# A change to a kernel

A Trainium2 kernel in raw Bass. Each change is traced through the code before it is run; then its result is given, and at the end why.

## The inputs

The reference program's inputs, by name, type and shape:

~~~text
x: float32 [2, 1024, 256]
ctx_1024: float32 [2, 64, 256]
L0_attn_norm_w: float32 [256]
L0_attn_in_proj_w: float32 [1024, 256]
L0_attn_conv_w: float32 [512, 4]
L0_attn_conv_b: float32 [512]
L0_attn_x_proj_w: float32 [48, 512]
L0_attn_dt_proj_w: float32 [512, 16]
L0_attn_dt_proj_b: float32 [512]
L0_attn_A_log: float32 [512, 16]
L0_attn_D: float32 [512]
L0_attn_out_proj_w: float32 [256, 512]
L0_xattn_W_qa: float32 [8, 256, 256]
L0_xattn_b_qa: float32 [8, 256]
L0_xattn_W_ka: float32 [8, 256, 256]
L0_xattn_b_ka: float32 [8, 256]
L0_xattn_W_va: float32 [8, 256, 256]
L0_xattn_b_va: float32 [8, 256]
L0_xattn_W_qt: float32 [8, 256, 256]
L0_xattn_b_qt: float32 [8, 256]
L0_xattn_W_kt: float32 [8, 256, 256]
L0_xattn_b_kt: float32 [8, 256]
L0_xattn_W_vt: float32 [8, 256, 256]
L0_xattn_b_vt: float32 [8, 256]
L0_xattn_W_o: float32 [8, 256, 256]
L0_xattn_b_o: float32 [8, 256]
L0_xattn_W_ffn: float32 [8, 256, 256]
L0_xattn_b_ffn: float32 [8, 256]
L0_xattn_gamma: float32 [8, 256]
L0_xattn_beta: float32 [8, 256]
L0_xattn_gating_factor: float32 [8]
L0_ffn_gate_w: float32 [8, 256]
L0_ffn_w1: float32 [8, 256, 256]
L0_ffn_b1: float32 [8, 256]
L0_ffn_w2: float32 [8, 256, 256]
L0_ffn_b2: float32 [8, 256]
L0_ffn_w3: float32 [8, 256, 256]
L0_ffn_b3: float32 [8, 256]
L0_ffn_sw1: float32 [256, 256]
L0_ffn_sb1: float32 [256]
L0_ffn_sw2: float32 [256, 256]
L0_ffn_sb2: float32 [256]
L0_ffn_sw3: float32 [256, 256]
L0_ffn_sb3: float32 [256]
~~~

## The kernel

This version passes the check below. Parts that the changes do not touch are left out, as marked.

~~~python
from contextlib import ExitStack
import numpy as np
import concourse.bass as bass
from concourse import mybir
F32 = mybir.dt.float32
F32R = mybir.dt.float32r
I32 = mybir.dt.int32
U32 = mybir.dt.uint32
ALU = mybir.AluOpType
ACT = mybir.ActivationFunctionType
AX = mybir.AxisListType
P = 128
SEQS, SEQ = 2, 1024
DM = 256
KD = DM // P
DI = 2 * DM
Q = DI // P
NS = 16
RANK = 16
TAPS = 4
TC = 512
NT = TC // P
CHUNKS = SEQS * SEQ // TC
CPS = SEQ // TC
HEADS, HD = 8, 32
HB = HEADS // 2
CTX = 64
KEYS = 2 * CTX
EXPERTS = 8
ALL = EXPERTS + 1
WRING, CRING = 2, 2
HRING = 3
DRING = 3
EPS = 1e-5
LINEAR = 30.0
VEC = {}
_at = 0
for _name, _n in (("norm_w", KD), ("conv_w", Q * TAPS), ("conv_b", Q), ("dt_b", Q), ("skip", Q), ("A_log", Q * NS),
                  ("bq", HB), ("bk", HB), ("bk_swap", HB), ("gamma", KD), ("beta", KD),
                  ("b1", ALL * KD), ("b3", ALL * KD), ("gate", 1)):
    VEC[_name] = (_at, _at + _n)
    _at += _n
VECS = _at
T_X1T, T_Q, T_ROT, T_S, T_PT = 0, 1, 2, 3, 4
T_RES = T_PT + 2 * (NT - 1) + 4
T_LNT, T_FFN, T_X2, T_X2T, T_GATE, T_TOP = range(T_RES + 1, T_RES + 7)
T_EXP = T_TOP
T_OUT = T_EXP + 2 * ALL + 2
PRE_TICKS = 4
SCAN_TICKS = 2 * NS + 3
def schedule():
    tick = lambda t: [("early", t), ("mid", t), ("late", t)]
    steps = [("pre", 0)] + tick(0) + [("pre", 1), ("pre", 2)] + tick(1) + [("pre", 3)] + tick(2)
    steps += [("pre", 4), ("early", 3), ("mid", 3), ("pre", 5), ("late", 3), ("pre", 6)]
    for t in range(4, PRE_TICKS):
        steps += tick(t)
    for s in range(SCAN_TICKS):
        t = PRE_TICKS + s
        steps += [("early", t), ("sum", s), ("mid", t), ("scan", s), ("late", t)]
    post = [("post", k) for k in range(4)]
    for t in range(PRE_TICKS + SCAN_TICKS, T_OUT + 1):
        steps += [post.pop(0)] if len(post) > 1 else []
        steps += tick(t)
    return steps + post
SCHEDULE = schedule()
class Signal:
    def __init__(self, sem, per):
        self.sem, self.per = sem, per
    def at(self, j, k):
        return self.sem, j * self.per + k + 1
def is_first(j):
    return isinstance(j, int) and j == 0
def block_kernel(nc, x, w_in, w_out, w_xp, w_dt, w_q, w_k, w_ks, w_v, w_o, w_f, w_gate, w13, w2, b2, vecs, rows,
                 ctx_t, rope_q, rope_k, out):
    ctx = ExitStack()
    with ctx:
        def sb(name, shape, dt=F32):
            return ctx.enter_context(nc.sbuf_tensor(name, shape, dt))
        def signal(name, per):
            s = Signal(ctx.enter_context(nc.semaphore(name)), per)
            signals[name] = s
            return s
        signals = {}
        ps = ctx.enter_context(nc.psum_tensor("ps", [P, 8, 512], F32))
        win = sb("win", [P, KD, 2 * DI])
        wout = sb("wout", [P, Q, DM])
        wxp = sb("wxp", [P, Q, P])
        wdt = sb("wdt", [RANK, DI])
        wq = sb("wq", [P, KD, 2 * DM])
        wo = sb("wo", [P, KD, DM])
# ... lines 91 to 109 left out
        xn = sb("xn", [P, NT, DM])
        u = sb("u", [P, Q, TC])
        sz = sb("sz", [P, Q, TC])
        delta = sb("delta", [P, Q, TC])
# ... lines 114 to 120 left out
        ctok = sb("ctok", [P, NT, NS])
        rows_t = sb("rows_t", [P, TC])
        dtr, brow = rows_t[0:RANK, :], rows_t[32:32 + NS, :]
# ... lines 124 to 127 left out
        xnt = yacc[:, NT // 2:NT, :]
# ... lines 129 to 179 left out
        brow_dram = nc.dram_tensor("brow_dram", (NS, TC), F32, kind="Internal").ap()
        comb_dram = nc.dram_tensor("comb_dram", (ALL, TC), F32, kind="Internal").ap()
        def rope_part(s):
            return rope[:, s, :].rearrange("p (o t) -> p o t", o=1).to_broadcast([P, 2, TC])
        def col(name, i=0, n=1):
            a = VEC[name][0] + i
            return vec[:, a:a + n]
# ... lines 187 to 197 left out
        xnt_ps = signal("xnt_ps", KD)
# ... lines 199 to 202 left out
        sz_done = signal("sz_done", Q)
# ... lines 204 to 208 left out
        rows_done = signal("rows_done", 1)
        ct_ps = signal("ct_ps", 1)
        ctok_done = signal("ctok_done", 1)
# ... lines 212 to 217 left out
        delta_done = signal("delta_done", Q)
        v_done = signal("v_done", Q)
# ... lines 220 to 230 left out
        res_done = signal("res_done", NT)
# ... lines 232 to 275 left out
        comb_out = signal("comb_out", 16)
        cbc_in = [signal(f"cbc_in{s}", 16 * len(range(s, EXPERTS, CRING))) for s in range(CRING)]
        w13_in = [signal(f"w13_in{s}", 16 * len(range(s, 2 * ALL, HRING))) for s in range(HRING)]
        hi_done = signal("hi_done", 2 * ALL)
        lo_done = signal("lo_done", 2 * ALL)
        w2_in = [signal(f"w2_in{s}", 16 * len(range(s, ALL, WRING))) for s in range(WRING)]
        a_ps = signal("a_ps", 2 * ALL)
        b_ps = signal("b_ps", 2 * ALL)
        th_done = signal("th_done", 2 * ALL)
        ga_done = signal("ga_done", 2 * ALL)
        gac_done = signal("gac_done", 2 * EXPERTS)
        gm_done = signal("gm_done", 2 * ALL)
        hh_done = signal("hh_done", 2 * ALL)
        o_ps = signal("o_ps", 2 * ALL)
        xo_done = signal("xo_done", NT)
        fin_done = signal("fin_done", NT)
        out_store = signal("out_store", 16)
        block = ctx.enter_context(nc.Block())
        def streams(eng, mixer, second):
            def body(i, first, last):
                for kind, step in SCHEDULE:
                    if kind in ("early", "mid", "late"):
                        if not first:
                            second(i - 1, step, kind)
                    elif not last:
                        mixer(i, kind, step)
            body(0, True, False)
            with eng.Fori(1, CHUNKS, 1) as i:
                body(i, False, False)
            body(CHUNKS, False, True)
        @block.sync
        def _(sp):
            for dst, src in ((ctxt, ctx_t), (wk, w_k), (wks, w_ks), (wv, w_v)):
                sp.dma_start(dst, src.rearrange("(k p) n -> p k n", p=P)).then_inc(w_setup.sem, 16)
            sp.dma_start(ropek, rope_k.rearrange("a p n -> p a n")).then_inc(w_setup.sem, 16)
            sp.dma_start(row_v, rows[:, 0:2 * DM]).then_inc(w_setup.sem, 16)
            sp.dma_start(row[:, :, :].rearrange("o a n -> o (a n)"), rows[:, 2 * DM:4 * DM]).then_inc(w_setup.sem, 16)
            sp.dma_start(vec[:, :], vecs).then_inc(w_setup.sem, 16)
            sp.dma_start(win[:, :, :], w_in.rearrange("(k p) n -> p k n", p=P)).then_inc(w_mix.sem, 16)
            sp.dma_start(wxp[:, :, :], w_xp.rearrange("(k p) n -> p k n", p=P)).then_inc(w_mix.sem, 16)
            sp.dma_start(wdt[:, :], w_dt).then_inc(w_mix.sem, 16)
            sp.dma_start(wout[:, :, :], w_out.rearrange("(k p) n -> p k n", p=P)).then_inc(w_mix.sem, 16)
            for dst, src in ((wq, w_q), (wo, w_o), (wf, w_f), (wgate, w_gate)):
                sp.dma_start(dst[:, :, :], src.rearrange("(k p) n -> p k n", p=P)).then_inc(w_att.sem, 16)
            sp.dma_start(b2s[:, :], b2).then_inc(w_att.sem, 16)
            def load_bbc(j, pair):
                if pair >= 2:
                    sp.wait_ge(*dbu_done.at(j, 2 * (2 * pair - 2)))
                sp.dma_start(bbc[:, pair % 2, :, :].rearrange("p a t -> p (a t)"),
                             brow_dram[2 * pair:2 * pair + 2, :].rearrange("a t -> (a t)").partition_broadcast(P)
                             ).then_inc(bbc_in[pair % 2].sem, 16)
            def mixer(j, kind, n):
                if kind == "pre" and n == 3:
                    sp.wait_ge(*res_done.at(j, 0))
                    sp.dma_start(xt[:, :, :], x[bass.ds(j, 1)].rearrange("a t p d -> p (a t) d")
                                 ).then_inc(xt_in.sem, 16)
                if kind == "pre" and n == 4:
                    sp.wait_ge(*rows_done.at(j, 1))
                    sp.dma_start(brow_dram, brow).then_inc(brow_out.sem, 16)
                    sp.wait_ge(*brow_out.at(j, 16))
                    load_bbc(j, 0)
                    load_bbc(j, 1)
                if kind == "scan" and n % 4 == 3 and (n + 5) // 4 < NS // 2:
                    load_bbc(j, (n + 5) // 4)
            def load_half(j, c):
                if c >= HRING:
                    sp.wait_ge(*lo_done.at(j, c - HRING + 1))
                else:
                    sp.wait_ge(*lo_done.at(j, 0))
                sp.dma_start(w13s[:, c % HRING, :, :, :].rearrange("p s k n -> p (s k n)"), w13[c]
                             ).then_inc(w13_in[c % HRING].sem, 16)
            def load_second(j, e):
                if e >= WRING:
                    sp.wait_ge(*o_ps.at(j, 2 * (e - WRING) + 2))
                else:
                    sp.wait_ge(*o_ps.at(j, 0))
                sp.dma_start(w2s[:, e % WRING, :], w2[e]).then_inc(w2_in[e % WRING].sem, 16)
            def load_comb(j, e):
                g = e - 1
                if g >= CRING:
                    sp.wait_ge(*gac_done.at(j, 2 * (g - CRING) + 2))
                sp.dma_start(cbc[:, g % CRING, :], comb_dram[e, :].partition_broadcast(P)
                             ).then_inc(cbc_in[g % CRING].sem, 16)
            def second(j, t, part):
                if part != "late":
                    return
                if t == 0:
                    sp.wait_ge(*q_done.at(j, 0))
                    sp.dma_start(rope[:, :, :], rope_q[bass.ds(j, 1)].rearrange("c a p t -> p (c a) t")
                                 ).then_inc(rope_in.sem, 16)
                if t == T_Q:
                    for s in range(2):
                        b = slice(2 * s, 2 * s + 2)
                        sp.wait_ge(*q_rows.at(j, 2 * s + 2))
                        sp.dma_start(qs[0:P:2, b, :], qr[1:P:2, b, :]).then_inc(qs_in[s].sem, 16)
                        sp.dma_start(qs[1:P:2, b, :], qr[0:P:2, b, :]).then_inc(qs_in[s].sem, 16)
                if t == T_LNT:
                    for c in range(HRING):
                        load_half(j, c)
                    for e in range(WRING):
                        load_second(j, e)
                if t == T_TOP:
                    sp.wait_ge(*combt_done.at(j, 1))
                    sp.dma_start(comb_dram, combt[0:ALL, :]).then_inc(comb_out.sem, 16)
                    sp.wait_ge(*comb_out.at(j, 16))
                    for e in range(1, CRING + 1):
                        load_comb(j, e)
                c = t - T_EXP + 1 + HRING
                if HRING <= c < 2 * ALL:
                    load_half(j, c)
                e, odd = divmod(t - T_EXP - 2, 2)
                if 0 <= e < ALL and odd == 0:
                    if 1 <= e and e + CRING < ALL:
                        load_comb(j, e + CRING)
                if 0 <= e < ALL and odd == 1 and e + WRING < ALL:
                    load_second(j, e + WRING)
                if t == T_OUT:
                    sp.wait_ge(*fin_done.at(j, NT))
                    sp.dma_start(out[bass.ds(j, 1)].rearrange("a t p d -> p (a t) d"), xa[:, :, :]
                                 ).then_inc(out_store.sem, 16)
            streams(sp, mixer, second)
            sp.wait_ge(*out_store.at(CHUNKS, 0))
        @block.gpsimd
        def _(pool):
# ... lines 400 to 405 left out
            for c in range(CHUNKS):
                pool.memset(keep[:, c:c + 1], 0.0 if c % CPS == 0 else 1.0).then_inc(consts.sem, 1)
            pool.memset(kblk[:, :, :], 0.0).then_inc(consts.sem, 1)
            pool.memset(vx[:, :, :], 1.0).then_inc(consts.sem, 1)
# ... lines 410 to 414 left out
            pool.affine_select(out=ident[:, :], in_=ident[:, :], compare_op=ALU.not_equal, fill=1.0,
                               base=0, pattern=[[-1, P]], channel_multiplier=1).then_inc(ident_set.sem, 1)
            def mixer(j, kind, n):
                if kind == "pre" and n == 0:
                    pool.wait_ge(*ms_done.at(j, 1))
                    if is_first(j):
                        pool.wait_ge(consts.sem, 7 + CHUNKS)
                    pool.tensor_tensor(rms[:, :], ms[:, :], power[:, :], ALU.pow).then_inc(rms_done.sem, 1)
                if kind == "scan":
                    if n == 0:
                        inputs(j, 0)
                    if n + 1 < 2 * NS:
                        inputs(j, n + 1)
                if kind == "post" and n == 2:
                    rstd_of(j, "x1")
            def inputs(j, i):
                n, h = divmod(i, 2)
                pool.wait_ge(*bbc_in[n // 2 % 2].at(j, 16 * (n // 4 + 1)))
                if i == 0:
                    pool.wait_ge(*v_done.at(j, Q))
                pool.wait_ge(*scan_done.at(j, max(0, 2 * (i - DRING) + 2)))
                pool.tensor_tensor(dbu[:, i % DRING, :, :], v[:, 2 * h:2 * h + 2, :],
                                   bbc[:, n // 2 % 2, n % 2, :].rearrange("p (o t) -> p o t", o=1)
                                   .to_broadcast([P, 2, TC]), ALU.mult).then_inc(dbu_done.sem, 1)
            def rstd_of(j, k):
                pool.wait_ge(*norm[k]["ve"].at(j, 1))
                pool.tensor_tensor(rstd[k][:, :], ve[k][:, :], power[:, :], ALU.pow
                                   ).then_inc(norm[k]["rstd"].sem, 1)
            def second(j, t, part):
                if part == "mid":
                    return
                if part == "early":
                    if t == T_ROT:
                        for s in range(2):
                            b = slice(2 * s, 2 * s + 2)
                            pool.wait_ge(*qs_in[s].at(j, 32))
                            pool.tensor_tensor(qs[:, b, :], qs[:, b, :], rope_part(1), ALU.mult
                                               ).then_inc(sin_done.sem, 1)
                    if t in (T_RES, T_X2):
                        rstd_of(j, "xl" if t == T_RES else "x2")
                    c = t - T_EXP + 1
                    if 0 <= c < 2 * ALL:
                        pool.wait_ge(*hi_done.at(j, c + 1))
                        pool.tensor_tensor(w13_lo[:, c % HRING, :, :, :].bitcast(F32R), w13s[:, c % HRING, :, :, :],
                                           w13_hi[:, c % HRING, :, :, :], ALU.subtract).then_inc(lo_done.sem, 1)
                    c = t - T_EXP - 1
                    if 2 <= c < 2 * ALL:
                        g, ib = divmod(c - 2, 2)
                        pool.wait_ge(*ga_done.at(j, c + 1))
                        pool.wait_ge(*cbc_in[g % CRING].at(j, 16 * (g // CRING + 1)))
                        pool.wait_ge(*gm_done.at(j, c - 1))
                        pool.tensor_tensor(gac[:, ib, :], ga[:, ib, :], cbc[:, g % CRING, :], ALU.mult
                                           ).then_inc(gac_done.sem, 1)
                    return
                if t == T_OUT:
                    rstd_of(j, "xo")
            streams(pool, mixer, second)
        @block.scalar
        def _(act):
            act.preload_act_table(ACT.Exp)
            act.wait_ge(w_setup.sem, 8 * 16)
            act.activation(neg_a[:, :], col("A_log", 0, Q * NS), ACT.Exp).then_inc(setup_act.sem, 1)
            act.activation(ratio[:, 0:1], col("gate"), ACT.Exp, scale=-1.0).then_inc(setup_act.sem, 1)
            def mixer(j, kind, n):
                if kind == "pre" and n == 0:
                    act.wait_ge(*xz_ps.at(j, 0))
                    act.dma_start(xn[:, :, :], x[bass.ds(j, 1)].rearrange("a t p d -> p (a t) d")
                                  ).then_inc(x_in.sem, 16)
                    act.wait_ge(*x_in.at(j, 16))
                    for t in range(NT):
                        last = act.activation(dbu[:, 0, t // 2, t % 2 * DM:(t % 2 + 1) * DM], xn[:, t, :], ACT.Square, accum_out=ssq[:, t:t + 1])
                    last.then_inc(sq_done.sem, 1)
                if kind == "pre" and n == 1:
                    for k in range(KD):
                        act.wait_ge(*xnt_ps.at(j, k + 1))
                        act.activation(xnt[:, k, :], ps[:, 2 + k, :], ACT.Copy, scale=col("norm_w", k)
                                       ).then_inc(xnt_done.sem, 1)
                if kind == "pre" and n == 2:
                    act.wait_ge(*yd_done.at(j, 0))
                    for q in range(Q):
                        convolution_start(j, q)
                if kind == "pre" and n == 3:
                    act.wait_ge(*yg_done.at(j, 0))
                    for pair in range(Q // 2):
                        for q in (2 * pair, 2 * pair + 1):
                            act.wait_ge(*xz_ps.at(j, Q + q + 1))
                            act.activation(sz[:, q, :], ps[:, q, :], ACT.Silu).then_inc(sz_done.sem, 1)
                        for q in (2 * pair, 2 * pair + 1):
                            act.wait_ge(*conv_done.at(j, pair * 2 * (TAPS - 1) + 2 * (TAPS - 2) + q % 2 + 1))
                            act.activation(u[:, q, :], u[:, q, :], ACT.Silu).then_inc(u_done.sem, 1)
                if kind == "pre" and n == 4:
                    act.wait_ge(*xp_ps.at(j, 1))
                    act.wait_ge(*brow_out.at(j, 0))
                    act.activation(rows_t[:, :], ps[:, 2, :], ACT.Copy).then_inc(rows_done.sem, 1)
                if kind == "pre" and n == 6:
                    for q in range(Q):
                        act.wait_ge(*ymin_done.at(j, q + 1))
                        act.activation(delta[:, q, :], delta[:, q, :], ACT.Exp).then_inc(exp_done.sem, 1)
                    for q in range(Q):
                        act.wait_ge(*exp_done.at(j, q + 1))
                        act.activation(delta[:, q, :], delta[:, q, :], ACT.Ln, bias=1.0).then_inc(ln_done.sem, 1)
                if kind == "scan":
                    for unit in range(2 * n + 2 if n else 0, min(2 * n + 4, NS * Q)):
                        if unit == 0:
                            act.wait_ge(*delta_done.at(j, Q))
                        m, q = divmod(unit, Q)
                        act.wait_ge(*scan_done.at(j, max(0, unit - 1)))
                        act.activation(ps[:, unit % 2, :], delta[:, q, :], ACT.Exp,
                                       scale=neg_a[:, q * NS + m:q * NS + m + 1]).then_inc(da_done.sem, 1)
                    m = n // 2 - 1
                    if n % 2 == 0 and 0 <= m < NS:
                        act.wait_ge(*scan_done.at(j, Q * (m + 1)))
                        act.activation(carry[:, m, :], hs[:, m % 2, :, TC - 1], ACT.Copy).then_inc(carry_done.sem, 1)
            def convolution_start(j, q):
                act.wait_ge(*xz_ps.at(j, q + 1))
                act.activation(xi[:, q, TAPS - 1:TAPS - 1 + TC], ps[:, q, :], ACT.Copy).then_inc(xi_done.sem, 1)
                act.activation(u[:, q, :], ps[:, q, :], ACT.Identity, scale=col("conv_w", q * TAPS + TAPS - 1),
                               bias=col("conv_b", q)).then_inc(tap_done.sem, 1)
            def second(j, t, part):
                if part == "mid":
                    return
                if part == "late":
                    if t == T_Q:
                        act.wait_ge(*o_ps.at(j, 0))
                        for b in range(HB):
                            act.wait_ge(*q_ps.at(j, b + 1))
                            act.activation(qr[:, b, :], ps[:, 4 + b, :], ACT.Identity, bias=col("bq", b)
                                           ).then_inc(q_rows.sem, 1)
                    if t == T_X1T:
                        for k in range(KD):
                            act.wait_ge(*x1t_ps.at(j, k + 1))
                            act.activation(x1t[:, k, :], ps[:, 4 + k, :], ACT.Copy).then_inc(x1t_done.sem, 1)
                    if t == T_TOP:
                        act.wait_ge(*ls_done.at(j, 1))
                        act.activation(el[:, :, :], ls[:, :, :], ACT.Exp).then_inc(el_done.sem, 1)
                        act.wait_ge(*combt_ps.at(j, 1))
                        act.wait_ge(*comb_out.at(j, 0))
                        act.activation(combt[:, :], ps[0:ALL, 7, :], ACT.Copy).then_inc(combt_done.sem, 1)
                    return
                for tile in range(NT):
# ... lines 555 to 572 left out
                if t == T_FFN:
                    for k in range(KD):
                        act.wait_ge(*xlt_ps.at(j, k + 1))
                        act.activation(x1t[:, k, :], ps[:, 4 + k, :], ACT.Identity, scale=col("gamma", k),
                                       bias=col("beta", k)).then_inc(xlt_done.sem, 1)
                if t == T_GATE:
                    for k in range(KD):
                        act.wait_ge(*x2t_ps.at(j, k + 1))
                        act.activation(x2_hi[:, k, :].bitcast(F32R), ps[:, 4 + k, :], ACT.Copy).then_inc(x2hi_done.sem, 1)
                c = t - T_EXP + 1
                if 0 <= c < 2 * ALL:
# ... lines 584 to 588 left out
                if 0 <= c < 2 * ALL:
# ... lines 590 to 592 left out
                    act.wait_ge(*gm_done.at(j, max(0, c - 1)))
                    act.activation(ga[:, ib, :], ps[:, 4, :], ACT.Identity, scale=0.5, bias=bias
                                   ).then_inc(ga_done.sem, 1)
                    act.activation(th[:, ib, :], ps[:, 4, :], ACT.Tanh, scale=0.5, bias=bias
                                   ).then_inc(th_done.sem, 1)
            streams(act, mixer, second)
        @block.tensor
        def _(pe):
# ... lines 601 to 614 left out
                    last = pe.matmul(o, ones[0:1, 0:CTX], row_v[:, a * DM:(a + 1) * DM], start=False, stop=True)
            last.then_inc(setup_pe.sem, 1)
            def transposes(bank, src, tiles, sig):
                for t in range(tiles):
                    last = pe.transpose(ps[:, bank, t * P:(t + 1) * P], src(t), ident[:, :])
                last.then_inc(sig.sem, 1)
            def mixer(j, kind, n):
                if kind == "pre" and n == 1:
                    if is_first(j):
                        pe.wait_ge(ident_set.sem, 1)
                        pe.wait_ge(w_mix.sem, 4 * 16)
                        pe.wait_ge(w_att.sem, 5 * 16)
                        pe.wait_ge(kv_done.sem, 2)
                        pe.wait_ge(gate_split.sem, 2)
                    pe.wait_ge(*xn_done.at(j, 1))
                    pe.wait_ge(*res_done.at(j, 0))
                    for k in range(KD):
                        transposes(2 + k, lambda t: xn[:, t, k * P:(k + 1) * P], NT, xnt_ps)
                if kind == "pre" and n == 2:
                    pe.wait_ge(*xnt_done.at(j, KD))
                    for m in range(Q):
                        input_block(j, m)
                if kind == "pre" and n == 3:
                    for m in range(Q, 2 * Q):
                        pe.wait_ge(*tap_done.at(j, m - Q + 1))
                        input_block(j, m)
                if kind == "pre" and n == 4:
                    pe.wait_ge(*sz_done.at(j, Q))
                    for q in range(Q):
                        pe.wait_ge(*u_done.at(j, q + 1))
                        last = pe.matmul(ps[:, 2, :], wxp[:, q, :], u[:, q, :], start=(q == 0), stop=(q == Q - 1))
                    last.then_inc(xp_ps.sem, 1)
                if kind == "pre" and n == 5:
                    pe.wait_ge(*rows_done.at(j, 1))
                    transposes(3, lambda t: rows_t[:, t * P:(t + 1) * P], NT, ct_ps)
                    for q in range(Q):
                        if q == 2:
                            pe.wait_ge(*ctok_done.at(j, 1))
                        pe.matmul(ps[:, (1 + q) % 4, :], wdt[:, q * P:(q + 1) * P], dtr,
                                  start=True, stop=True).then_inc(dp_ps.sem, 1)
                if kind == "scan" and 2 <= n < 2 * NS + 2:
                    state_rows(j, *divmod(n - 2, 2))
                if kind == "post" and n == 0:
                    for t in range(NT):
                        pe.wait_ge(*y_done.at(j, (NS - 1) * NT + t + 1))
                    for q in range(Q):
                        transposes(q, lambda t: yacc[:, t, q * P:(q + 1) * P], NT, yt_ps)
                if kind == "post" and n == 2:
                    for t in range(NT):
                        for q in range(Q):
                            if t == 0:
                                pe.wait_ge(*yg_done.at(j, q + 1))
                            last = pe.matmul(ps[:, 2 + t // 2, t % 2 * DM:(t % 2 + 1) * DM], v[:, q, t * P:(t + 1) * P],
                                             wout[:, q, :], start=(q == 0), stop=(q == Q - 1))
                        last.then_inc(out_ps.sem, 1)
            def input_block(j, m):
                for k in range(KD):
                    last = pe.matmul(ps[:, m % Q, :], win[:, k, m * P:(m + 1) * P], xnt[:, k, :],
                                     start=(k == 0), stop=(k == KD - 1))
                last.then_inc(xz_ps.sem, 1)
            def state_rows(j, n, half):
                for t in range(2 * half, 2 * half + 2):
                    pe.wait_ge(*scan_done.at(j, Q * (n + 1)))
                    pe.wait_ge(*y_done.at(j, max(0, n * NT + t - 1)))
                    transposes(2 + t % 2, lambda q: hs[:, n % 2, q, t * P:(t + 1) * P], Q, ht_ps)
            def second(j, t, part):
                if part == "early":
                    second_early(j, t)
                if part == "late":
                    second_late(j, t)
            def second_early(j, t):
                if t == T_X1T:
                    pe.wait_ge(*x1_done.at(j, NT))
                    pe.wait_ge(*xo_done.at(j, 0))
                    pe.wait_ge(*hh_done.at(j, 0))
                    for k in range(KD):
                        transposes(4 + k, lambda t: x1[:, t, k * P:(k + 1) * P], NT, x1t_ps)
                if t == T_Q:
                    pe.wait_ge(*x1t_done.at(j, KD))
                    for b in range(HB):
                        for k in range(KD):
                            last = pe.matmul(ps[:, 4 + b, :], wq[:, k, b * P:(b + 1) * P], x1t[:, k, :],
                                             start=(k == 0), stop=(k == KD - 1))
                        last.then_inc(q_ps.sem, 1)
                for tile in range(NT):
                    if t == T_S + 2 * tile:
                        pe.wait_ge(*q_done.at(j, 2))
                        if tile:
                            pe.wait_ge(*p_done.at(j, tile))
                        if tile >= 2:
                            pe.wait_ge(*ont_done.at(j, tile - 1))
                        for b in range(HB):
                            last = pe.matmul(ps[:, 4 + b // 2, b % 2 * 2 * KEYS:(b % 2 + 1) * 2 * KEYS],
                                             qr[:, b, tile * P:(tile + 1) * P],
                                             kblk[:, bass.ds(j // CPS, 1), b * 2 * KEYS:(b + 1) * 2 * KEYS]
# ... lines 710 to 720 left out
            def gate_rows(j, c, s, sig):
                products(ps[:, 4 + s, :], lambda w, k: w[:, c % HRING, s, k, :], (w13_hi, w13_lo),
                         lambda x, k: x[:, k, :], (x2_hi, x2_lo)).then_inc(sig.sem, 1)
            def products(o, left, ls, right, rs):
                terms = [(ls[0], rs[0]), (ls[1], rs[0]), (ls[0], rs[1])]
                for i, (l, r) in enumerate(terms):
                    for k in range(KD):
                        last = pe.matmul(o, left(l, k).bitcast(F32R), right(r, k).bitcast(F32R),
                                         start=(i == 0 and k == 0), stop=(i == len(terms) - 1 and k == KD - 1))
                return last
            def second_late(j, t):
# ... lines 732 to 804 left out
            def out_cols(tile):
                return ps[:, 6 + tile // 2, tile % 2 * DM:(tile % 2 + 1) * DM]
            streams(pe, mixer, second)
        @block.vector
        def _(dve):
            dve.wait_ge(w_setup.sem, 8 * 16)
            dve.wait_ge(iota_set.sem, 1)
            dve.tensor_copy(iota8[:, :], iota_i[:, :]).then_inc(setup_dve.sem, 1)
            dve.tensor_scalar(half_b1[:, :], col("b1", 0, ALL * KD), 0.5, None, ALU.mult).then_inc(setup_dve.sem, 1)
            dve.wait_ge(setup_act.sem, 2)
            dve.tensor_scalar(neg_a[:, :], neg_a[:, :], -1.0, None, ALU.mult).then_inc(setup_dve.sem, 1)
            dve.tensor_scalar(ratio[:, 1:2], ratio[:, 0:1], 1.0, None, ALU.add).then_inc(setup_dve.sem, 1)
            dve.wait_ge(setup_dve.sem, 4)
# ... lines 818 to 828 left out
            for s in range(SEQS):
                for g in range(4):
# ... lines 831 to 833 left out
                    if g % 2:
                        last = dve.tensor_scalar(o, i, ratio[r, 2:3], None, ALU.mult)
                    else:
                        last = dve.tensor_copy(o, i)
            last.then_inc(kv_done.sem, 1)
# ... lines 839 to 848 left out
            def mixer(j, kind, n):
                if kind == "pre" and n == 0:
                    dve.wait_ge(*sq_done.at(j, 1))
                    dve.tensor_scalar(ms[:, :], ssq[:, :], 1.0 / DM, EPS, ALU.mult, ALU.add).then_inc(ms_done.sem, 1)
                    dve.wait_ge(*hist_out.at(j, 0))
                    dve.wait_ge(*ht_ps.at(j, 0))
                    dve.wait_ge(*carry_done.at(j, 0))
                    dve.tensor_scalar(xi[:, :, 0:TAPS - 1], hist[:, :, :], keep[:, bass.ds(j, 1)], None, ALU.mult
                                      ).then_inc(hist_in.sem, 1)
                    dve.tensor_scalar(carry[:, :, :], carry[:, :, :], keep[:, bass.ds(j, 1)], None, ALU.mult
                                      ).then_inc(carry_kept.sem, 1)
                if kind == "pre" and n == 1:
                    dve.wait_ge(*rms_done.at(j, 1))
                    for t in range(NT):
                        last = dve.tensor_scalar(xn[:, t, :], xn[:, t, :], rms[:, t:t + 1], None, ALU.mult)
                    last.then_inc(xn_done.sem, 1)
                if kind == "pre" and n == 2:
                    convolution(j, 0)
                    convolution(j, 1)
                    dve.tensor_copy(hist[:, :, :], xi[:, :, TC:TC + TAPS - 1]).then_inc(hist_out.sem, 1)
                if kind == "pre" and n == 5:
                    dve.wait_ge(*ct_ps.at(j, 1))
                    dve.tensor_copy(ctok[:, :, :], ps[:, 3, :].rearrange("p (t n) -> p t n", t=NT)[:, :, 64:64 + NS]
                                    ).then_inc(ctok_done.sem, 1)
                    for q in range(Q):
                        dve.wait_ge(*dp_ps.at(j, q + 1))
                        dve.tensor_scalar(delta[:, q, :], ps[:, (1 + q) % 4, :], col("dt_b", q), LINEAR,
                                          ALU.add, ALU.min).then_inc(ymin_done.sem, 1)
                if kind == "pre" and n == 6:
                    for q in range(Q):
                        dve.wait_ge(*ln_done.at(j, q + 1))
                        dve.scalar_tensor_tensor(out=delta[:, q, :], in0=ps[:, (1 + q) % 4, :], scalar=col("dt_b", q),
                                                 in1=delta[:, q, :], op0=ALU.add, op1=ALU.max
                                                 ).then_inc(delta_done.sem, 1)
                    for q in range(Q):
                        dve.wait_ge(*delta_done.at(j, q + 1))
                        dve.tensor_tensor(v[:, q, :], delta[:, q, :], u[:, q, :], ALU.mult).then_inc(v_done.sem, 1)
                if kind == "sum" and 3 <= n < 2 * NS + 3:
                    sum_states(j, *divmod(n - 3, 2))
                if kind == "scan":
                    for unit in range(2 * n, min(2 * n + 2, NS * Q)):
                        m, q = divmod(unit, Q)
                        if unit == 0:
                            dve.wait_ge(*carry_kept.at(j, 1))
                        dve.wait_ge(*da_done.at(j, unit + 1))
                        dve.wait_ge(*dbu_done.at(j, n + 1))
                        if m >= 2 and q == 0:
                            dve.wait_ge(*ht_ps.at(j, (m - 1) * NT))
                            dve.wait_ge(*carry_done.at(j, m - 1))
                        dve.tensor_tensor_scan(hs[:, m % 2, q, 0:TC], ps[:, unit % 2, :], dbu[:, n % DRING, q % 2, :],
                                               carry[:, m, q:q + 1], ALU.mult, ALU.add).then_inc(scan_done.sem, 1)
                if kind == "post" and n == 0:
                    for q in range(Q):
                        dve.wait_ge(*yt_ps.at(j, q + 1))
                        dve.wait_ge(*dbu_done.at(j, 2 * NS))
                        dve.scalar_tensor_tensor(out=v[:, q, :], in0=u[:, q, :], scalar=col("skip", q),
                                                 in1=ps[:, q, :], op0=ALU.mult, op1=ALU.add).then_inc(yd_done.sem, 1)
                if kind == "post" and n == 1:
                    for q in range(Q):
                        dve.wait_ge(*yd_done.at(j, q + 1))
                        dve.tensor_tensor(v[:, q, :], v[:, q, :], sz[:, q, :], ALU.mult).then_inc(yg_done.sem, 1)
                if kind == "post" and n == 2:
                    for t in range(NT):
                        dve.wait_ge(*out_ps.at(j, t // 2 * 2 + 2))
                        if t == 0:
                            dve.wait_ge(*xt_in.at(j, 16))
                        dve.scalar_tensor_tensor(out=x1[:, t, :], in0=xt[:, t, :], scalar=2.0,
                                                 in1=ps[:, 2 + t // 2, t % 2 * DM:(t % 2 + 1) * DM],
                                                 op0=ALU.mult, op1=ALU.add).then_inc(res_done.sem, 1)
                    for t in range(NT):
                        row_stats(j, "x1", x1, t, res_done)
                    deviations(j, "x1")
                if kind == "post" and n == 3:
                    normalise(j, "x1", x1, x1, x1_done)
            def convolution(j, pair):
                done = pair * 2 * (TAPS - 1)
                for k in range(TAPS - 1):
                    for q in (2 * pair, 2 * pair + 1):
# ... lines 927 to 932 left out
                        dve.scalar_tensor_tensor(out=u[:, q, :], in0=xi[:, q, k:k + TC], scalar=col("conv_w", q * TAPS + k),
                                                 in1=u[:, q, :], op0=ALU.mult, op1=ALU.add).then_inc(conv_done.sem, 1)
                        done += 1
            def sum_states(j, n, half):
                for t in range(2 * half, 2 * half + 2):
                    c = ctok[:, t, n:n + 1]
                    dve.wait_ge(*ht_ps.at(j, n * NT + t + 1))
                    if n == 0:
                        dve.wait_ge(*ctok_done.at(j, 1))
                        dve.wait_ge(*xz_ps.at(j, 2 * Q))
                        dve.tensor_scalar(yacc[:, t, :], ps[:, 2 + t % 2, :], c, None, ALU.mult).then_inc(y_done.sem, 1)
                    else:
                        dve.wait_ge(*y_done.at(j, (n - 1) * NT + t + 1))
                        dve.scalar_tensor_tensor(out=yacc[:, t, :], in0=ps[:, 2 + t % 2, :], scalar=c,
                                                 in1=yacc[:, t, :], op0=ALU.mult, op1=ALU.add).then_inc(y_done.sem, 1)
            def row_stats(j, k, src, t, before):
                dve.wait_ge(*before.at(j, t + 1))
                dve.bn_stats(stat[k][:, 6 * t:6 * t + 6], src[:, t, :]).then_inc(norm[k]["stats"].sem, 1)
            def deviations(j, k):
                st = stat[k][:, :].rearrange("p (t n) -> p t n", t=NT)
                mean = mv[k][:, :].rearrange("p (t n) -> p t n", t=NT)
                dve.wait_ge(*norm[k]["stats"].at(j, NT))
                spot = ("x1", "xl", "x2", "xo").index(k)
                dve.wait_ge(*norm[k]["held"].at(j, 0))
                dve.memset(carrier[0:1, spot:spot + 1], 0.0).then_inc(norm[k]["held"].sem, 1)
                for t in range(NT):
                    last = dve.bn_aggr(mean[:, t, :], st[:, t, :])
                last.then_inc(norm[k]["aggr"].sem, NT)
                dve.wait_ge(*norm[k]["aggr"].at(j, NT))
                dve.tensor_scalar(ve[k][:, :], mean[:, :, 1], EPS, None, ALU.add).then_inc(norm[k]["ve"].sem, 1)
            def normalise(j, k, src, dst, after):
                mean = mv[k][:, :].rearrange("p (t n) -> p t n", t=NT)
                dve.wait_ge(*norm[k]["rstd"].at(j, 1))
                for t in range(NT):
                    dve.tensor_scalar(dst[:, t, :], src[:, t, :], mean[:, t, 0:1], rstd[k][:, t:t + 1],
                                      ALU.subtract, ALU.mult).then_inc(after.sem, 1)
            def second(j, t, part):
                if part == "mid":
                    second_mid(j, t)
                if part == "late":
                    second_late(j, t)
            def second_mid(j, t):
                if t == T_ROT:
                    for s in range(2):
# ... lines 977 to 979 left out
                        dve.wait_ge(*qs_in[s].at(j, 32))
                        dve.tensor_tensor(qr[:, b, :], qr[:, b, :], rope_part(0), ALU.mult).then_inc(cos_done.sem, 1)
                for tile in range(NT):
                    if t == T_PT + 2 * tile + 2:
# ... lines 984 to 989 left out
                        dve.tensor_tensor(on[:, :].rearrange("p (h d) -> p h d", h=HEADS), heads[:, :, 0:HD],
                                          rec[:, :].rearrange("p (h o) -> p h o", o=1).to_broadcast([P, HEADS, HD]),
                                          ALU.mult).then_inc(on_done.sem, 1)
                    if t == T_PT + 2 * tile + 4:
                        dve.wait_ge(*ao_ps.at(j, tile + 1))
# ... lines 995 to 1021 left out
            def second_late(j, t):
# ... lines 1023 to 1040 left out
                if 0 <= c < 2 * ALL:
# ... lines 1042 to 1048 left out
                    dve.scalar_tensor_tensor(out=gm[:, ib, :], in0=th[:, ib, :], scalar=1.0,
                                             in1=(gac if c >= 2 else ga)[:, ib, :],
                                             op0=ALU.add, op1=ALU.mult).then_inc(gm_done.sem, 1)
                    dve.wait_ge(*gm_done.at(j, c + 1))
                    dve.wait_ge(*b_ps.at(j, c + 1))
                    dve.wait_ge(*o_ps.at(j, max(0, c - 1)))
                    dve.scalar_tensor_tensor(out=hh[:, ib, :], in0=ps[:, 5, :], scalar=col("b3", c),
                                             in1=gm[:, ib, :], op0=ALU.add, op1=ALU.mult).then_inc(hh_done.sem, 1)
                if t == T_OUT:
                    for tile in range(NT):
# ... lines 1059 to 1065 left out
            def wide(a):
                return a.to_broadcast([P, NT, EXPERTS])
# ... lines 1068 to 1091 left out
            def combine_weights(j):
                dve.wait_ge(*el_done.at(j, 1))
                dve.tensor_reduce(se[:, :], el[:, :, :], AX.X, ALU.add).then_inc(top_done.sem, 1)
                dve.wait_ge(*top_done.at(j, 4))
                dve.reciprocal(re[:, :], se[:, :]).then_inc(top_done.sem, 1)
                dve.wait_ge(*top_done.at(j, 5))
                dve.tensor_tensor(pr[:, :, :], el[:, :, :], wide(re[:, :].rearrange("p (t o) -> p t o", o=1)), ALU.mult
                                  ).then_inc(top_done.sem, 2)
                dve.wait_ge(*top_done.at(j, 7))
                dve.tensor_tensor(comb[:, :, 1:ALL], pr[:, :, :], mk2[:, :, :], ALU.mult).then_inc(comb_done.sem, 1)
            streams(dve, mixer, second)
        return signals
def _swap(a):
    return a.reshape(*a.shape[:-1], -1, 2)[..., ::-1].reshape(a.shape)
def _pairs(a, t):
    n = a.shape[0]
    return np.concatenate([a.reshape(n, HEADS, HD), t.reshape(n, HEADS, HD)], axis=2).reshape(n, 2 * DM)
def _rope_tables(positions):
    inv = (1.0 / 10000.0 ** (np.arange(0, HD, 2, dtype=np.float32) / np.float32(HD))).astype(np.float32)
    freqs = positions.astype(np.float32)[:, None] * inv[None, :]
    emb = np.concatenate([freqs, freqs], axis=-1).T
    sign = np.where(np.arange(HD) % 2 == 0, -1.0, 1.0).astype(np.float32)[:, None]
    cos, sin = np.cos(emb).astype(np.float32), (np.sin(emb) * sign).astype(np.float32)
    return np.stack([np.tile(cos, (P // HD, 1)), np.tile(sin, (P // HD, 1))])
def _layout(I):
    A = {k: np.asarray(v) for k, v in I.items()}
# ... lines 1118 to 1138 left out
    arrays = {
# ... lines 1140 to 1150 left out
        "rope_k": _rope_tables(np.tile(np.arange(CTX), SEQS)),
    }
    return {k: np.ascontiguousarray(v) for k, v in arrays.items()}
def kernel(**inputs):
    import concourse.bacc as bacc
    from concourse.bass_utils import run_bass_kernel_spmd
    nc = bacc.Bacc("TRN2", target_bir_lowering=False, num_devices=1)
    arrays = _layout(inputs)
    args = [nc.dram_tensor(f"in_{n}", a.shape, mybir.dt.from_np(a.dtype), kind="ExternalInput").ap()
            for n, a in arrays.items()]
    out = nc.dram_tensor("out", (CHUNKS, NT, P, DM), F32, kind="ExternalOutput").ap()
    block_kernel(nc, *args, out)
    r = run_bass_kernel_spmd(nc, [{f"in_{n}": a for n, a in arrays.items()}], core_ids=[0])
    return r.results[0]["out"].reshape(SEQS, SEQ, DM)
~~~

## The check

Each version is built for the chip and then run in the instruction-level simulator with its race detector on. The run must end, and the outputs must be finite and agree with the reference within bounds. A version can fail by a data race, a semaphore race, a deadlock, NaN or inf, wrong values, a read of memory that it has not written, or a refusal by the build. The simulator fills memory that was never written with NaN and refuses most reads of bytes that still belong to an earlier tile.

## Change 1, to the kernel above

~~~diff
--- before.py
+++ after.py
@@ -50,16 +50,16 @@
 SCAN_TICKS = 2 * NS + 3
 def schedule():
     tick = lambda t: [("early", t), ("mid", t), ("late", t)]
-    steps = [("pre", 0)] + tick(0) + [("pre", 1), ("pre", 2)] + tick(1) + [("pre", 3)] + tick(2)
-    steps += [("pre", 4), ("early", 3), ("mid", 3), ("pre", 5), ("late", 3), ("pre", 6)]
-    for t in range(4, PRE_TICKS):
+    steps = [("pre", 0), ("pre", 1), ("post", 2), ("pre", 2), ("post", 3), ("pre", 3)] + tick(0)
+    steps += [("pre", 4), ("pre", 5)] + tick(1) + [("pre", 6)]
+    for t in range(2, PRE_TICKS):
         steps += tick(t)
     for s in range(SCAN_TICKS):
         t = PRE_TICKS + s
         steps += [("early", t), ("sum", s), ("mid", t), ("scan", s), ("late", t)]
-    post = [("post", k) for k in range(4)]
+    post = [("post", 0), ("post", 1)]
     for t in range(PRE_TICKS + SCAN_TICKS, T_OUT + 1):
-        steps += [post.pop(0)] if len(post) > 1 else []
+        steps += [post.pop(0)] if post else []
         steps += tick(t)
     return steps + post
 SCHEDULE = schedule()
@@ -297,6 +297,9 @@
                     if kind in ("early", "mid", "late"):
                         if not first:
                             second(i - 1, step, kind)
+                    elif kind == "post" and step >= 2:
+                        if not first:
+                            mixer(i - 1, kind, step)
                     elif not last:
                         mixer(i, kind, step)
             body(0, True, False)
@@ -430,8 +433,8 @@
             def inputs(j, i):
                 n, h = divmod(i, 2)
                 pool.wait_ge(*bbc_in[n // 2 % 2].at(j, 16 * (n // 4 + 1)))
-                if i == 0:
-                    pool.wait_ge(*v_done.at(j, Q))
+                if i < 2:
+                    pool.wait_ge(*v_done.at(j, 2 * i + 2))
                 pool.wait_ge(*scan_done.at(j, max(0, 2 * (i - DRING) + 2)))
                 pool.tensor_tensor(dbu[:, i % DRING, :, :], v[:, 2 * h:2 * h + 2, :],
                                    bbc[:, n // 2 % 2, n % 2, :].rearrange("p (o t) -> p o t", o=1)
@@ -487,7 +490,7 @@
                 if kind == "pre" and n == 1:
                     for k in range(KD):
                         act.wait_ge(*xnt_ps.at(j, k + 1))
-                        act.activation(xnt[:, k, :], ps[:, 2 + k, :], ACT.Copy, scale=col("norm_w", k)
+                        act.activation(xnt[:, k, :], ps[:, k, :], ACT.Copy, scale=col("norm_w", k)
                                        ).then_inc(xnt_done.sem, 1)
                 if kind == "pre" and n == 2:
                     act.wait_ge(*yd_done.at(j, 0))
@@ -505,7 +508,7 @@
                 if kind == "pre" and n == 4:
                     act.wait_ge(*xp_ps.at(j, 1))
                     act.wait_ge(*brow_out.at(j, 0))
-                    act.activation(rows_t[:, :], ps[:, 2, :], ACT.Copy).then_inc(rows_done.sem, 1)
+                    act.activation(rows_t[:, :], ps[:, 6, :], ACT.Copy).then_inc(rows_done.sem, 1)
                 if kind == "pre" and n == 6:
                     for q in range(Q):
                         act.wait_ge(*ymin_done.at(j, q + 1))
@@ -515,8 +518,8 @@
                         act.activation(delta[:, q, :], delta[:, q, :], ACT.Ln, bias=1.0).then_inc(ln_done.sem, 1)
                 if kind == "scan":
                     for unit in range(2 * n + 2 if n else 0, min(2 * n + 4, NS * Q)):
-                        if unit == 0:
-                            act.wait_ge(*delta_done.at(j, Q))
+                        if unit < Q:
+                            act.wait_ge(*delta_done.at(j, unit + 1))
                         m, q = divmod(unit, Q)
                         act.wait_ge(*scan_done.at(j, max(0, unit - 1)))
                         act.activation(ps[:, unit % 2, :], delta[:, q, :], ACT.Exp,
@@ -627,31 +630,31 @@
                         pe.wait_ge(kv_done.sem, 2)
                         pe.wait_ge(gate_split.sem, 2)
                     pe.wait_ge(*xn_done.at(j, 1))
-                    pe.wait_ge(*res_done.at(j, 0))
                     for k in range(KD):
-                        transposes(2 + k, lambda t: xn[:, t, k * P:(k + 1) * P], NT, xnt_ps)
+                        transposes(k, lambda t: xn[:, t, k * P:(k + 1) * P], NT, xnt_ps)
                 if kind == "pre" and n == 2:
                     pe.wait_ge(*xnt_done.at(j, KD))
                     for m in range(Q):
+                        if m == 2:
+                            pe.wait_ge(*res_done.at(j, 0))
                         input_block(j, m)
                 if kind == "pre" and n == 3:
                     for m in range(Q, 2 * Q):
                         pe.wait_ge(*tap_done.at(j, m - Q + 1))
                         input_block(j, m)
                 if kind == "pre" and n == 4:
-                    pe.wait_ge(*sz_done.at(j, Q))
                     for q in range(Q):
                         pe.wait_ge(*u_done.at(j, q + 1))
-                        last = pe.matmul(ps[:, 2, :], wxp[:, q, :], u[:, q, :], start=(q == 0), stop=(q == Q - 1))
+                        last = pe.matmul(ps[:, 6, :], wxp[:, q, :], u[:, q, :], start=(q == 0), stop=(q == Q - 1))
                     last.then_inc(xp_ps.sem, 1)
                 if kind == "pre" and n == 5:
                     pe.wait_ge(*rows_done.at(j, 1))
-                    transposes(3, lambda t: rows_t[:, t * P:(t + 1) * P], NT, ct_ps)
+                    transposes(7, lambda t: rows_t[:, t * P:(t + 1) * P], NT, ct_ps)
                     for q in range(Q):
-                        if q == 2:
-                            pe.wait_ge(*ctok_done.at(j, 1))
-                        pe.matmul(ps[:, (1 + q) % 4, :], wdt[:, q * P:(q + 1) * P], dtr,
+                        pe.wait_ge(*sz_done.at(j, q + 1))
+                        pe.matmul(ps[:, q, :], wdt[:, q * P:(q + 1) * P], dtr,
                                   start=True, stop=True).then_inc(dp_ps.sem, 1)
+                    pe.wait_ge(*ctok_done.at(j, 1))
                 if kind == "scan" and 2 <= n < 2 * NS + 2:
                     state_rows(j, *divmod(n - 2, 2))
                 if kind == "post" and n == 0:
@@ -868,21 +871,23 @@
                     dve.tensor_copy(hist[:, :, :], xi[:, :, TC:TC + TAPS - 1]).then_inc(hist_out.sem, 1)
                 if kind == "pre" and n == 5:
                     dve.wait_ge(*ct_ps.at(j, 1))
-                    dve.tensor_copy(ctok[:, :, :], ps[:, 3, :].rearrange("p (t n) -> p t n", t=NT)[:, :, 64:64 + NS]
+                    dve.tensor_copy(ctok[:, :, :], ps[:, 7, :].rearrange("p (t n) -> p t n", t=NT)[:, :, 64:64 + NS]
                                     ).then_inc(ctok_done.sem, 1)
                     for q in range(Q):
                         dve.wait_ge(*dp_ps.at(j, q + 1))
-                        dve.tensor_scalar(delta[:, q, :], ps[:, (1 + q) % 4, :], col("dt_b", q), LINEAR,
+                        dve.tensor_scalar(delta[:, q, :], ps[:, q, :], col("dt_b", q), LINEAR,
                                           ALU.add, ALU.min).then_inc(ymin_done.sem, 1)
                 if kind == "pre" and n == 6:
                     for q in range(Q):
                         dve.wait_ge(*ln_done.at(j, q + 1))
-                        dve.scalar_tensor_tensor(out=delta[:, q, :], in0=ps[:, (1 + q) % 4, :], scalar=col("dt_b", q),
+                        dve.scalar_tensor_tensor(out=delta[:, q, :], in0=ps[:, q, :], scalar=col("dt_b", q),
                                                  in1=delta[:, q, :], op0=ALU.add, op1=ALU.max
                                                  ).then_inc(delta_done.sem, 1)
-                    for q in range(Q):
-                        dve.wait_ge(*delta_done.at(j, q + 1))
-                        dve.tensor_tensor(v[:, q, :], delta[:, q, :], u[:, q, :], ALU.mult).then_inc(v_done.sem, 1)
+                        if q % 2 == 1:
+                            for r in (q - 1, q):
+                                dve.wait_ge(*delta_done.at(j, r + 1))
+                                dve.tensor_tensor(v[:, r, :], delta[:, r, :], u[:, r, :], ALU.mult
+                                                  ).then_inc(v_done.sem, 1)
                 if kind == "sum" and 3 <= n < 2 * NS + 3:
                     sum_states(j, *divmod(n - 3, 2))
                 if kind == "scan":
~~~

### Trace

1. Hunks in diff order.
 - `schedule()`: a body now runs pre 0, pre 1, post 2, pre 2, post 3, pre 3, tick 0, pre 4, pre 5, tick 1, pre 6, ticks 2 and 3, the scan, then post 0 and post 1 among the late ticks.
 - `streams`: `post` with step 2 or 3 calls `mixer(i - 1, ...)` unless `first`.
 - Pool `inputs`: `v_done` wait split over i = 0 and 1.
 - ACT pre 1 reads banks 0,1 (was 2,3); pre 4 reads bank 6 (was 2); scan waits `delta_done` unit by unit.
 - PE pre 1 uses banks 0,1 and loses the `res_done` wait; pre 2 gains it at m = 2; pre 4 uses bank 6 and loses `sz_done`; pre 5 transposes into bank 7, puts dt products in bank q with a `sz_done` wait each, and ends on `ctok_done`.
 - DVE pre 5 and 6 follow the banks; `v` is formed in pairs.

2. Does every step run once per chunk? Ticks 0, 1, then `range(2, PRE_TICKS)` = 2, 3, then 4 to 38, then up to `T_OUT`: complete. Body 0 skips post 2/3 through `if not first`. A middle body i runs them for i-1. Body CHUNKS = 4 takes the new `elif` before `elif not last`, so chunk 3 gets its post 2/3 while pre, scan, post 0 and 1 are skipped. Four runs each.

3. Banks 0,1 in pre 1. The previous users are the post 0 transposes `transposes(q, lambda t: yacc...)`, read by DVE into `yd_done`. Can PE overwrite them while DVE reads? PE waits `xn_done.at(j, 1)`. DVE issues that work after post 1 of j-1, which waits `yd_done.at(j, q + 1)` for q = 0..3. All four reads are therefore complete. The removed `res_done` wait guarded banks 2,3 only, which pre 1 no longer writes.

4. ACT pre 1 writes `xnt`, an alias of `yacc[:, 2:4]`. The post 0 transposes of j-1 read it. The Trainium skill's TensorE page states that MATMULs start and complete in program order, and a transpose is one, so `xnt_ps` comes after those reads. The alias holds.

5. Post 2 of j-1 now sits between pre 1 and pre 2. PE writes banks 2,3 after `yg_done.at(j, q + 1)`, which follows the `yd_done` reads of all four banks. In pre 2, m = 0 and 1 write banks 0,1 after `xnt_done.at(j, KD)`; m = 2 waits `res_done.at(j, 0)`, meaning all 4 residual reads of j-1. Body 0 uses the same base-value wait that pre 1 used. DVE reads of banks 2,3 beside PE writes to 0,1 are on different banks.

6. Does that wait form a cycle? DVE post 2 needs `out_ps` (PE post 2, issued before PE pre 2) and `xt_in.at(j-1, 16)` (loaded in pre 3 of the previous body). DVE issues post 2 before its pre 2 convolutions. Pool reaches `rstd_of(j, "x1")` right after pre 0, and its only wait is `ve`, set by DVE post 2. DVE post 3 waits that rstd after pre 2, whose input blocks PE supplies once `res_done` is full. No cycle appears.

7. Lifetimes stretched by the move. `xt` of j-1 is now read in body j; the next load in SP pre 3 waits `res_done.at(j, 0)`, so neither data nor `xt_in` count can run ahead. `v` of j-1 is read by PE in post 2; DVE pre 6 overwrites it after DVE itself waited `out_ps` up to 4. `x1` is written later than before, after every tick of second(j-2) in DVE order, and PE reads it at tick 0 after `x1_done.at(j, NT)`. `u` keeps ACT's `yd_done.at(j, 0)`, `sz` keeps `yg_done.at(j, 0)`. Some allocations are left out, so hidden aliases cannot be examined.

8. Bank 6 in pre 4: could it still hold FFN output of j-2, given `out_cols` in banks 6,7? PE tick 0 is issued before pre 4 and waits `xo_done.at(j, 0)` with j the second's chunk, so every earlier tile counted by `xo_done` is finished. The DVE lines that read `out_cols` are left out. Body 0 has no earlier FFN, and `kv_done` covers setup. Tick 0's own transposes use banks 4,5.

9. Bank 6 and 7 against tick 1. T_Q writes `ps[:, 4 + b, :]`, banks 4..7. By then PE has waited `rows_done.at(j, 1)` (ACT finished bank 6) and the new trailing `ctok_done.at(j, 1)` (DVE finished bank 7). Banks 4,5 are covered by `x1t_done.at(j, KD)`. That trailing wait looks like an extra but is exactly what orders bank 7.

10. Can pre 4/5 stall on tick 0 or 1? ACT tick 0 late needs `x1t_ps`, from PE tick 0, which needs DVE post 3: all issued earlier. DVE copies `ctok` before its `dp_ps` waits, and PE waits `ctok_done` after issuing the four products. SP pre 4 waits `rows_done`, which needs nothing from SP tick 1; `qs` shuffles follow and feed tick 2, later on every queue.

11. Dropped `sz_done.at(j, Q)` in pre 4. It protected bank 2 as destination; the destination is now bank 6. In pre 5, bank q last held input block Q+q, read by ACT as `sz[:, q, :]`; `sz_done.at(j, q + 1)` precedes the matmul, in ACT's order 0,1,2,3.

12. DVE pre 5 and 6 read bank q where PE wrote bank q. Scan exps start at banks 0,1: unit 0 waits `delta_done` 1 and writes bank 0, whose second read made that increment. Unit 1 waits 2 for bank 1. Unit 2 waits 3 and `scan_done` 1; unit 3 waits 4 and `scan_done` 2. A middle unit such as 30 needs `scan_done` 29, as before. Banks 2,3 receive `state_rows` only after `scan_done.at(j, Q)`, and DVE waited all four `delta_done` counts before scanning.

13. Pool: i = 0 uses `v[:, 0:2]`, waits `v_done` 2; i = 1 uses `v[:, 2:4]`, waits 4. DVE produces r = 0,1,2,3 in that order. Later trips inherit 4. ACT's squares in `dbu[:, 0]` precede through `sq_done` and the DVE chain.

14. New operands: fp32 tiles of 512 columns fill one bank each, the PSUM page's limit; only ACT and DVE read them. No allocation grows.

15. Weighing: no printed line yields a fault. The riskiest new access is the pre 4/5 use of banks 6,7 beside the attention and FFN stages; `xo_done.at(j, 0)` in tick 0 closes it before, and `rows_done` plus the trailing `ctok_done` wait close it after. The remaining doubt is aliasing in unprinted allocations. The forecast is a pass.

Verdict before the run: it passes the check (chance of passing: 85 in 100).

### Result

The version passed the check.

## Why change 1 passed

A near version failed with a data race:

~~~text
PsumBankConflict: PSUM bank conflict (core 0): PE WRITE(ps) and the earlier DVE READ(ps) both use PSUM bank 7, partitions 0-31, and nothing orders them: the earlier instruction is DVE instruction #234 and engine PE is only synchronized with DVE instructions through #233.
Prior Instruction I-5419 : DVE TensorCopy wait:S[ct_ps]>=R[DVE_tmp_5284] out=[dt.float32@ctok_set:[[64, 128], [1, 64]]] in=[dt.float32@ps_set+3648:[[4096, 128], [128, 4], [1, 16]]]  update:S[ctok_done]++1
[cut]
~~~

From that version to this one:

~~~diff
--- before.py
+++ after.py
@@ -655,4 +655,5 @@
                         pe.matmul(ps[:, q, :], wdt[:, q * P:(q + 1) * P], dtr,
                                   start=True, stop=True).then_inc(dp_ps.sem, 1)
+                    pe.wait_ge(*ctok_done.at(j, 1))
                 if kind == "scan" and 2 <= n < 2 * NS + 2:
                     state_rows(j, *divmod(n - 2, 2))
@@ -694,5 +695,4 @@
                 if t == T_Q:
                     pe.wait_ge(*x1t_done.at(j, KD))
-                    pe.wait_ge(*ctok_done.at(j + 1, 0))
                     for b in range(HB):
                         for k in range(KD):
~~~

The tightest place is PSUM bank 7. In pre 5 PE transposes `rows_t` into it and DVE copies 64 values out into `ctok`. Tick 1 follows on PE, and its `T_Q` matmuls write `ps[:, 4 + b, :]`, so b = 3 lands in bank 7. The trailing `pe.wait_ge(*ctok_done.at(j, 1))` in pre 5 orders that write after the copy.

In the passing kernel the copy read bank 3, and the wait under `if q == 2` protected it before a dt product reused that bank. The change removed that wait.

The near version instead waited in `T_Q` on `ctok_done.at(j + 1, 0)`. There j is the second half's chunk, i - 1 in body i, so the wait is `at(i, 0)` = i + 1. The copy of body i brings the count to `at(i, 1)` = i + 2. In body 1 that is 2 against 3, so the wait was met by body 0's copy.

The message fits: DVE #234 is the `ct_ps` copy that raises `ctok_done`, and PE is synchronized only through #233. The PE instruction is cut off; the b = 3 matmul is the likely one.

The rule that two engines on one bank need an order comes from the message and the PSUM page.

On a chip. No chip run of this version is shown, and a pass in the simulator leaves that open.

The trace in hindsight. The forecast was right. 

Step 9 decided it: it set `T_Q`'s banks 4..7 against the `ctok` copy and named the trailing `ctok_done` wait as what orders bank 7. The near run confirms that for bank 7.

Recounted and holding: ticks 4 to 38, four runs of post 2 and 3, `scan_done` 29 for unit 30, `v_done` 2 and 4.

Steps 7 and 8 leaned in part on left-out lines, namely the allocations, the DVE reads of `out_cols` and setup behind `kv_done`. The pass settles those doubts, including step 15's aliasing doubt, for the simulator only.

To carry over. When a read moves to another PSUM bank, find that bank's next writer in the other pipelined stage and check that its engine waits for this chunk's read. With two chunks in one body, compute the wait's value using the chunk index that the enclosing function receives.
